# A change to a kernel

A Trainium2 kernel in Tile. Each change is traced through the code before it is run; then its result is given, and at the end why.

## The inputs

The reference program's inputs, by name, type and shape:

~~~text
x: float32 [8, 128, 64, 64]
L0_conv_off_w: float32 [27, 128, 3, 3]
L0_conv_off_b: float32 [27]
L0_conv_w: float32 [128, 128, 3, 3]
L0_conv_b: float32 [128]
L0_conv_gamma: float32 [128]
L0_conv_beta: float32 [128]
L1_conv_gate_w: float32 [4, 128]
L1_conv_gate_b: float32 [4]
L1_conv_gate_bias: float32 [4]
L1_conv_expert_w: float32 [4, 128, 128, 3, 3]
L1_conv_expert_b: float32 [4, 128]
L1_conv_shared_w: float32 [128, 128, 3, 3]
L1_conv_shared_b: float32 [128]
~~~

## The kernel

This version passes the check below. Parts that the changes do not touch are left out, as marked.

~~~python
from contextlib import ExitStack
import concourse.bass as bass
import concourse.tile as tile
from concourse import mybir
from concourse._compat import with_exitstack
from concourse.masks import make_identity
F32 = mybir.dt.float32
I32 = mybir.dt.int32
AF = mybir.ActivationFunctionType
ALU = mybir.AluOpType
AX = mybir.AxisListType
PSUM = bass.MemoryType.PSUM
DRAM = bass.MemoryType.DRAM
P = 128
H = W = 64
HW = H * W
HP = WP = H + 2
TAPS = 9
NT = HW // P
CH = 512
NCH = HW // CH
TPC = CH // P
# ... lines 23 to 28 left out
GN_EPS = 1e-5
BN_EPS = 1e-5
REACH = 2
NR = 2 * REACH + 1
T = 4
Q = T + 2 * REACH
HALF = Q * Q
NCOL = 15
NROW = H // T
NB = NROW // 2
GT = 3
NGR = NCOL // GT
M = 3 * T
WB = W + 2
ROWPAD = REACH
NQI = H + 2 * ROWPAD
XSTEP = TAPS * T
# ... lines 46 to 51 stand in the diff
PLANE = 3 * WB
ROW = 3 * PLANE
@with_exitstack
def deform_moe_conv(
    ctx: ExitStack,
# ... lines 57 to 72 left out
):
    nc = tc.nc
    B = x.shape[0]
    const = ctx.enter_context(tc.tile_pool(name="const", bufs=1))
    small = ctx.enter_context(tc.tile_pool(name="small", bufs=2))
    dram = ctx.enter_context(tc.tile_pool(name="dram", bufs=1, space=DRAM))
# ... lines 79 to 89 left out
    nhalf = const.tile([P, 1], F32, name="nhalf")
    nc.gpsimd.memset(nhalf, -0.5)
    db_sb = const.tile([P, 1], F32, name="db_sb")
    gamma_sb = const.tile([P, 1], F32, name="gamma_sb")
    beta_sb = const.tile([P, 1], F32, name="beta_sb")
    ydram = [dram.tile([P, HW], F32, name=f"yd{b}") for b in range(B)]
    ymv = const.tile([P, 2], F32, name="ymv")
    def rsqrt(dst, var, eps):
        ve = small.tile([P, 1], F32, name="ve")
        nc.vector.tensor_scalar(ve, var, eps, None, ALU.add)
        nc.gpsimd.tensor_tensor(dst, ve, nhalf, ALU.pow)
    def group_affine(ps_s, stats, scale=None, shift=None):
        mv = small.tile([P, 2], F32, name="mv")
        nc.vector.bn_aggr(mv, stats)
        pm = ps_s.tile([P, 4], F32, name="pm", tag="pss")
        nc.tensor.matmul(pm[:, 0:1], lhsT=gsel, rhs=mv[:, 0:1], start=True, stop=True)
        d = small.tile([P, 1], F32, name="d")
        nc.vector.tensor_tensor(d, mv[:, 0:1], pm[:, 0:1], ALU.subtract)
        e = small.tile([P, 1], F32, name="e")
        nc.vector.scalar_tensor_tensor(e, d, d, mv[:, 1:2], ALU.mult, ALU.add)
        pv = ps_s.tile([P, 4], F32, name="pv", tag="pss")
        nc.tensor.matmul(pv[:, 0:1], lhsT=gsel, rhs=e, start=True, stop=True)
        gm = small.tile([P, 1], F32, name="gm")
        nc.vector.tensor_tensor(gm, mv[:, 0:1], d, ALU.subtract)
        if scale is None:
            scale = small.tile([P, 1], F32, name="scale")
            shift = small.tile([P, 1], F32, name="shift")
        rsqrt(scale, pv[:, 0:1], GN_EPS)
        nc.vector.scalar_tensor_tensor(shift, gm, -1.0, scale, ALU.mult, ALU.mult)
        pooled = small.tile([P, 1], F32, name="pooled")
        nc.vector.tensor_tensor(pooled, d, scale, ALU.mult)
        return scale, shift, pooled
# ... lines 122 to 130 left out
    rowwise = [dram.tile([H, 27, W], F32, name=f"rowwise{b}") for b in range(B)]
    colwise = [dram.tile([TAPS, W, H], F32, name=f"colwise{b}") for b in range(B)]
    tables_y, tables_x = (
        [dram.tile([n], F32, name=f"tab{a}{i}") for i in range(2)]
        for a, n in (("y", (H + 2 * REACH) * GROW), ("x", NROW * JROW))
    )
    y_table, x_table = ([t[b % 2] for b in range(B)] for t in (tables_y, tables_x))
    steps = const.tile([P, NR], F32, name="steps")
    for r in range(NR):
        nc.gpsimd.memset(steps[:, r : r + 1], float(REACH - r))
# ... lines 141 to 144 left out
    most = const.tile([P, B], F32, name="most")
    pads = [const.tile([P, NQI, W], F32, name=f"pad{i}") for i in range(2)]
    count_i = const.tile([1, 1], I32, name="count_i")
    def dense():
        with ExitStack() as st:
            st.enter_context(tc.manual_schedule())
            a1 = st.enter_context(tc.tile_pool(name="d1", bufs=1))
# ... lines 152 to 161 stand in the diff
                nc.gpsimd.memset(t[:, ROWPAD + H :], 0.0)
            offw_sb = a1.tile([P, TAPS, 32], F32, name="offw_sb")
            nc.gpsimd.memset(offw_sb[:, :, 27:32], 0.0)
            offu_sb = [a1.tile([P, 3, 32], F32, name=f"offu_sb{i}") for i in range(2)]
            offb_sb = a1.tile([P, 1], F32, name="offb_sb")
# ... lines 167 to 176 left out
            for i, at in ((0, 0), (1, H - 1)):
                for half in (slice(0, W), slice(W, P)):
                    nc.gpsimd.affine_select(
                        out=nudge[half, i : i + 1], in_=nudge[half, i : i + 1],
                        compare_op=ALU.is_equal,
                        fill=0.0, base=-at, pattern=[[0, 1]], channel_multiplier=1,
                    )
            combos = [a1.tile([P, H // 2, W], F32, name=f"combo{i}") for i in range(2)]
            sides = slice(0, W), slice(W, P)
            raw_off = combos[1].rearrange("p h w -> p (h w)")[:, OFF_AT : OFF_AT + 18 * W].rearrange(
                "p (v t n) -> p v t n", v=3, t=2
            )
            space = combos[0].rearrange("p h w -> p (h w)")
            dist, mask = space[:, 0:YSTEP], space[0:W, YSTEP : 2 * YSTEP]
            early_x = space[W:P, 2 * YSTEP : 2 * YSTEP + NR * 2 * EARLY * XSTEP].rearrange(
                "p (i n) -> p i n", i=NR
            )
            x_wts = [a1.tile([P, XROW], F32, name=f"xwts{i}") for i in range(3)]
            y_wts = [a1.tile([P, T, 3, W, 3], F32, name=f"ywts{i}") for i in range(2)]
            for t in y_wts:
                nc.gpsimd.memset(t, 0.0)
            samples = [a1.tile([P, 31, 3, WB], F32, name=f"samples{i}") for i in range(2)]
            dw_sb = a1.tile([P, TAPS, P], F32, name="dw_sb")
            ystats = a1.tile([P, B, NB + 1, 6], F32, name="ystats")
            ymvs = a1.tile([P, B, 2], F32, name="ymvs")
            count_f = a1.tile([1, 1], F32, name="count_f")
# ... lines 203 to 223 stand in the diff
                    for c in range(NCH)
                ]
                for c in range(NCH):
                    nc.vector.bn_stats(stats[:, c, :], part[c])
# ... lines 228 to 253 stand in the diff
                for c in range(0, NCH, 2):
                    nc.scalar.activation(part[c], part[c], AF.Identity, bias=shift, scale=scale)
                    nc.vector.tensor_scalar(
                        part[c + 1], part[c + 1], scale, shift, ALU.mult, ALU.add
                    )
                    yield from pause(2)
                yield from pause(2)
# ... lines 261 to 264 left out
                even, odd = two[:, :, 0], two[:, :, 1]
                def combine(j):
                    lo, hi, op = (
                        (0, 2, ALU.subtract), (1, 2, ALU.add), (2, 1, ALU.subtract),
                        (1, 3, ALU.subtract),
                    )[j]
                    for half in range(2):
                        rows = [
                            pad[:, ROWPAD - 1 + H // 2 * half + i :][:, 0 : H // 2 : 2]
# ... lines 274 to 276 left out
                        nc.vector.tensor_tensor(
                            combo_of[j][:, half * n : half * n + n], *rows, op
                        )
                        yield from pause(2)
# ... lines 281 to 285 left out
                def tap(j, kx):
                    if kx == 1:
                        pcs[j] = ps_c.tile([P, CH], F32, name="pc", tag="pc")
                    lo, hi = max(0, 1 - kx), min(W, W + 1 - kx)
                    for q in range(4):
                        nc.tensor.matmul(
                            pcs[j][32 * q : 32 * q + 32].rearrange("p (h w) -> p h w", w=W)[
                                :, :, lo:hi
                            ],
                            lhsT=weight_of[j][:, kx],
                            rhs=combo_of[j][:, 8 * q : 8 * q + 8, lo + kx - 1 : hi + kx - 1],
                            start=(kx == 1), stop=(kx == 2),
                            skip_group_check=True,
# ... lines 299 to 335 stand in the diff
                turned = omc.rearrange("p w h -> p h w")
                if b:
                    nc.scalar.copy(turned, by_rows)
                else:
                    nc.scalar.copy(turned[:, 0 : H // 8], by_rows[:, 0 : H // 8])
                    nc.vector.tensor_copy(turned[:, H // 8 :], by_rows[:, H // 8 :])
                yield from pause(4)
                for j in range(4):
                    (nc.sync if b or j % 2 == 0 else nc.scalar).dma_start(
# ... lines 345 to 351 stand in the diff
                nc.vector.tensor_reduce(
                    most[:, b : b + 1], omr, AX.X, ALU.max, apply_absolute_value=True
                )
# ... lines 355 to 361 stand in the diff
                    places = [(slice(lo, hi), slice(lo + 1 - k, hi + 1 - k), k)]
                    if k == 2:
                        places.append((slice(0, 1), slice(0, 1), 0))
                    if k == 0:
                        places.append((slice(H - 1, H), slice(H - 1, H), 2))
# ... lines 367 to 380 stand in the diff
                    return bass.AP(
                        tensor=one.tensor, offset=one.offset - 1,
                        ap=[list(one.ap[0])] + [step[d] for d in dims],
                    )
                by_y, by_mask = (
                    t.rearrange("p (v j u) -> p v j u", v=3, u=3) for t in (dist[sides[0]], mask)
                )
                by_x = dist[sides[1]].rearrange("p (j u v) -> p j u v", v=3, u=3)
                for i in range(2):
                    nc.vector.tensor_scalar(
# ... lines 391 to 396 stand in the diff
                yield from pause(2)
                def tent(one, d, i, parts):
                    nc.scalar.activation(one, d, AF.Abs, bias=steps[parts, i : i + 1])
# ... lines 400 to 413 stand in the diff
                    (by_mask[:, :, W - 1, 2], raw_off[sides[0], :, 1, W - 1]),
                ):
# ... lines 416 to 429 stand in the diff
                        for c in range(2):
                            q = first + c + i - REACH - left
                            if 0 <= q < Q:
                                yield first + c, q, slot + c
                def to_table(engine, first, step, part):
                    engine.dma_start(
                        out=bass.AP(
                            tensor=x_table[b].tensor,
                            offset=x_table[b].offset + first,
                            ap=[[step, part.shape[0]], [JROW, part.shape[1]], [1, XSTEP]],
                        ),
                        in_=part,
                    )
                def store_x(i, j0, engines):
                    by_rows = work[W:P, i, j0 * XSTEP :].rearrange("p (j k) -> p j k", k=XSTEP)
                    parts = [
                        (slice(2 + c, W - 2, T), c + i, c, T * XSTEP) for c in range(T)
                    ]
                    pairs = {}
                    for w, q, slot in edges(i):
                        pairs.setdefault(w // T, []).append((w, q, slot))
# ... lines 451 to 458 left out
                def store_early(j0, engines):
                    def block(rows, tents, j):
                        return early_x[rows, tents, j * XSTEP : (j + 1) * XSTEP]
                    k = 0
                    for j in range(j0, j0 + 2):
                        at = x_table[b].offset + j * JROW
                        for c in range(T):
                            engines[k % len(engines)].dma_start(
                                out=bass.AP(
                                    tensor=x_table[b].tensor,
                                    offset=at + c * XROW + c * XSTEP,
                                    ap=[[T * XSTEP, NCOL], [XROW, NR], [1, XSTEP]],
                                ),
                                in_=block(slice(2 + c, W - 2, T), slice(0, NR), j),
                            )
                            k += 1
                        for w in (0, 1, W - 2, W - 1):
                            mine = [
                                (i, q, slot) for i in range(NR) for v, q, slot in edges(i)
                                if v == w
                            ]
                            i, q, slot = mine[0]
                            engines[k % len(engines)].dma_start(
                                out=bass.AP(
                                    tensor=x_table[b].tensor,
                                    offset=at + q * XROW + slot * XSTEP,
                                    ap=[[0, 1], [XROW, len(mine)], [1, XSTEP]],
                                ),
                                in_=block(slice(w, w + 1), slice(i, i + len(mine)), j),
                            )
                            k += 1
                def masked(i):
                    nc.vector.tensor_tensor(work[0:W, i], work[0:W, i], mask, ALU.mult)
                if b:
                    for i in range(NR):
                        yield from tent(work[:, i], dist, i, slice(0, P))
# ... lines 495 to 512 stand in the diff
                    load_y(1, k, nc.gpsimd)
                for i in range(NR):
                    store_x(i, 2 * EARLY, (nc.sync,))
            def load_y(g, k, engine):
                if g >= len(bands):
                    return
                b, j = bands[g]
                h, r = divmod(k, T)
                at = HALF * h + r * Q
                engine.dma_start(
                    out=y_wts[g % 2][at : at + NR * Q, r].rearrange("p a b c -> p (a b c)"),
                    in_=bass.AP(
                        tensor=y_table[b].tensor,
                        offset=y_table[b].offset + (2 * T * j + k) * GROW + (NR - 1) * YSTEP,
                        ap=[[GROW - YSTEP, NR], [0, Q], [1, YSTEP]],
                    ),
                )
            def load_x(g, engine, parts=((0, (NCOL + 1) * T),)):
                if g >= len(bands):
                    return
                b, j = bands[g]
                for slot, n in parts:
                    for h in range(2):
                        engine.dma_start(
                            out=x_wts[g % 3][
                                HALF * h : HALF * h + HALF, slot * XSTEP : (slot + n) * XSTEP
                            ],
                            in_=bass.AP(
                                tensor=x_table[b].tensor,
                                offset=x_table[b].offset + (2 * j + h) * JROW + slot * XSTEP,
                                ap=[[0, Q], [XROW, Q], [1, n * XSTEP]],
                            ),
                        )
            def pick(g):
                b, j = bands[g]
                for h in range(2):
                    one = pads[b % 2][:, 2 * T * j + T * h : 2 * T * j + T * h + 1, 0:1]
                    nc.vector.tensor_copy(
                        picked[g % 2][:, :, h],
                        bass.AP(
                            tensor=one.tensor, offset=one.offset,
                            ap=[list(one.ap[0]), [T, NCOL], [W, Q], [1, Q]],
                        ),
                    )
            def pixels(g):
# ... lines 558 to 564 stand in the diff
                            picked[g % 2][:, c0 + c].rearrange("p h y x -> p (h y x)"),
# ... lines 566 to 572 stand in the diff
            def weights(n):
                if n >= len(bands) * NGR:
                    return
                g, q = divmod(n, NGR)
                s = a6.tile([P, M, 3 * (GT * T + 2)], F32, name="s")
                by_x = x_wts[g % 3].rearrange("p (c m x) -> p m c x", m=M, x=3)
                by_y = y_wts[g % 2].rearrange("p r y w x -> p (r y) w x")
                main = GT * T * q
                parts = [(2 * (q == 0), main, 2 + main, GT * T)]
                if q == 0:
                    parts.append((0, NCOL * T, 0, 2))
                if q == NGR - 1:
                    parts.append((GT * T, NCOL * T + 2, W - 2, 2))
                for at, c, w, k in parts:
                    nc.vector.tensor_tensor(
                        s[:, :, 3 * at : 3 * (at + k)].rearrange("p m (c x) -> p m c x", x=3),
                        by_x[:, :, c : c + k], by_y[:, :, w : w + k], ALU.mult,
                    )
                ss[n] = s
            def sample(n):
                g, q = divmod(n, NGR)
                s, wide = ss.pop(n), 3 * width(q)
                pq = ps_q.tile([P, 2, CH], F32, name="pq")
                by_m = pq[:, :, 0 : M * wide].rearrange("p h (m k) -> p h m k", m=M)
                at = 0
                for c in range(GT * q, GT * q + GT):
                    k = 3 * (T + 2 * (c in (0, NCOL - 1)))
                    for h in range(2):
                        rows = slice(HALF * h, HALF * h + HALF)
                        nc.tensor.matmul(
                            by_m[:, h, :, at : at + k],
                            lhsT=xts[g][rows, c],
                            rhs=s[rows, :, at : at + k],
                            start=True, stop=True,
                        )
                    at += k
                t = samples[g % 2]
                one = t[:, 6:7, 0, 0:1]
                first = 0 if q == 0 else 2 + GT * T * q
                nc.scalar.copy(
                    bass.AP(
                        tensor=one.tensor, offset=one.offset + first,
                        ap=[
                            list(one.ap[0]), [M * PLANE, 2], [PLANE, M], [WB + 1, 3],
                            [1, width(q)],
                        ],
                    ),
                    by_m.rearrange("p h m (a x) -> p h m x a", x=3),
                )
                by_h = t[:, 6:30].rearrange("p (h m) x w -> p h m x w", h=2)
                if q == 0:
                    nc.vector.tensor_copy(by_h[:, :, :, 2, 1], by_m[..., 0])
                if q == NGR - 1:
                    nc.vector.tensor_copy(by_h[:, :, :, 0, W], by_m[..., wide - 1])
# ... lines 627 to 638 left out
            def conv(g):
                b, j = bands[g]
                o = 2 * T * j - 1
                spans = (
                    [(0, 7)] if j == 0 else [(o, 8)] if j < NB - 1 else [(o, 5), (o + 5, 4)]
                )
                for e, (o, n) in enumerate(spans):
                    py = ps_y.tile([P, CH], F32, name="py")[:, 0 : n * W]
                    for i in range(TAPS):
                        yy, xx = divmod(i, 3)
                        m = 3 * (o + 1 - yy - 2 * T * j + 2) + yy
                        nc.tensor.matmul(
                            py,
                            lhsT=dw_sb[:, 3 * (2 - yy) + 2 - xx],
                            rhs=samples[g % 2][:, m : m + 3 * n - 2 : 3, xx, 1 : W + 1],
                            start=(i == 0), stop=(i == TAPS - 1),
                        )
                        yield
                    y = a3.tile([P, CH], F32, name="y")[:, 0 : n * W]
# ... lines 658 to 667 stand in the diff
            nc.sync.dma_start(out=raw_w.rearrange("p k s t -> p k (s t)"), in_=off_w)
            nc.sync.dma_start(out=raw_b.rearrange("p s t -> p (s t)"), in_=off_b)
            reversed_w = offw_sb[:, :, 0:27].rearrange("p k (s t) -> p k s t", t=TAPS)
            offb_row = raw[0:1, TAPS * 30 : TAPS * 33]
            reversed_b = offb_row.rearrange("p (s t) -> p s t", t=TAPS)
            for k in range(TAPS):
                nc.scalar.copy(reversed_w[:, :, :, k], raw_w[:, :, :, TAPS - 1 - k])
            for k in range(TAPS):
                nc.scalar.copy(reversed_b[:, :, k], raw_b[:, :, TAPS - 1 - k])
# ... lines 677 to 683 left out
            def reach():
                near = a1.tile([P, B], F32, name="near")
                nc.vector.tensor_scalar(near, most, float(REACH), None, ALU.is_lt)
                pn = ps_c.tile([P, CH], F32, name="pn", tag="pc")[:, 0:B]
                nc.tensor.matmul(pn[0:1], lhsT=ones_r, rhs=near, start=True, stop=True)
                nc.vector.tensor_reduce(count_f, pn[0:1], AX.X, ALU.add)
                nc.vector.tensor_copy(count_i, count_f)
            u1, u2 = offu_sb
            nc.gpsimd.tensor_tensor(u2, offw_sb[:, 0:3], offw_sb[:, 6:9], ALU.add)
            nc.gpsimd.tensor_tensor(u1, u2, offw_sb[:, 3:6], ALU.add)
            nc.gpsimd.tensor_tensor(u2, u2, offw_sb[:, 3:6], ALU.subtract)
            for u in offu_sb:
                nc.scalar.activation(u, u, AF.Copy, scale=0.5)
# ... lines 697 to 744 stand in the diff
                    pick(2)
                if g < len(bands):
                    close(g)
                xts.pop(g - 1, None)
                if j == 1 and b:
                    nc.vector.bn_aggr(ymvs[:, b - 1], ystats[:, b - 1])
                if (b, j) == (B - 1, 1):
                    reach()
            nc.vector.bn_aggr(ymvs[:, B - 1], ystats[:, B - 1])
# ... lines 754 to 756 left out
            nc.vector.tensor_reduce(vsum, ymvs[:, :, 1], AX.X, ALU.add)
            nc.vector.bn_aggr(ymv, mstats)
            nc.vector.scalar_tensor_tensor(
                ymv[:, 1:2], vsum, 1.0 / B, ymv[:, 1:2], ALU.mult, ALU.add
            )
    def general():
        with ExitStack() as st:
            a1 = st.enter_context(tc.tile_pool(name="g1", bufs=1))
# ... lines 765 to 768 left out
            ps_s = st.enter_context(tc.tile_pool(name="ps_s", bufs=1, space=PSUM))
            ps_o = st.enter_context(tc.tile_pool(name="ps_o", bufs=1, space=PSUM))
            ps_x = st.enter_context(tc.tile_pool(name="ps_x", bufs=1, space=PSUM))
            ps_t = st.enter_context(tc.tile_pool(name="ps_t", bufs=2, space=PSUM))
# ... lines 773 to 778 left out
            pad = padded(a1, "pad")
# ... lines 780 to 786 left out
            for half in range(2):
                rows = slice(64 * half, 64 * half + 64)
# ... lines 789 to 793 left out
            for half in range(2):
                rows = slice(64 * half, 64 * half + 64)
# ... lines 796 to 818 left out
            def prepare(b, made):
# ... lines 820 to 826 left out
                scale, shift, _ = group_affine(ps_s, stats)
                for c in range(NCH):
                    part = pad[:, 1 + 8 * c : 9 + 8 * c, 1 : W + 1]
# ... lines 830 to 833 left out
                for h in range(2):
                    po = ps_o.tile([P, TH, 27], F32, name="po")
                    for c in range(TH // TPC):
                        pc = ps_o.tile([27, CH], F32, name="pc")
                        r = 8 * (h * (TH // TPC) + c)
                        for k in range(TAPS):
                            ky, kx = divmod(k, 3)
# ... lines 841 to 907 left out
            def sample(b, wts, idx, between):
                for g in range(NCH):
                    py = ps_y.tile([P, CH], F32, name="py")
                    for k in range(TAPS):
                        pt = ps_t.tile([P, TPC, P], F32, name="pt")
                        for j in range(TPC):
                            t = g * TPC + j
                            quad = gp.tile([P, 4 * P], F32, name="quad")
                            nc.gpsimd.indirect_dma_start(
                                out=quad,
                                out_offset=None,
                                in_=tables[b % 2],
                                in_offset=bass.IndirectOffsetOnAxis(ap=idx[:, t, k : k + 1], axis=0),
                            )
                            acc = ap4.tile([P, P], F32, name="acc")
                            nc.scalar.activation(
                                acc, quad[:, 0:P], AF.Copy, scale=wts[:, t, k, 0:1]
                            )
                            for s in range(1, 4):
                                nc.vector.scalar_tensor_tensor(
                                    acc, quad[:, s * P : (s + 1) * P], wts[:, t, k, s : s + 1], acc,
                                    ALU.mult, ALU.add,
                                )
                            nc.tensor.transpose(pt[:, j, :], acc, ident)
                        val = ap4.tile([P, CH], F32, name="val", bufs=2)
                        nc.scalar.copy(val, pt.rearrange("p j c -> p (j c)"))
                        nc.tensor.matmul(
                            py, lhsT=dw_sb[:, k, :], rhs=val, start=(k == 0), stop=(k == TAPS - 1)
                        )
                    y = a2.tile([P, CH], F32, name="yg")
                    nc.scalar.activation(y, py, AF.Identity, bias=db_sb)
                    nc.vector.bn_stats(ystats[:, b * NCH + g, :], y)
                    nc.sync.dma_start(out=ydram[b][:, g * CH : (g + 1) * CH], in_=y)
                    next(between, None)
                    next(between, None)
            made = {}
# ... lines 944 to 951 left out
    def layer1():
# ... lines 953 to 958 left out
        with ExitStack() as st:
            st.enter_context(tc.manual_schedule())
            b1 = st.enter_context(tc.tile_pool(name="b1", bufs=1))
            b2 = st.enter_context(tc.tile_pool(name="b2", bufs=2))
            ps_s = st.enter_context(tc.tile_pool(name="ps_s", bufs=1, space=PSUM))
            ps_m = st.enter_context(tc.tile_pool(name="ps_m", bufs=7, space=PSUM))
            NG = 4
            TR = H // 2 // NG
# ... lines 967 to 983 left out
            def load(b):
# ... lines 985 to 987 left out
                for q in range(4):
                    part = slice(q * HW // 4, (q + 1) * HW // 4)
# ... lines 990 to 1011 left out
            def prepare(b, made):
# ... lines 1013 to 1038 left out
                pv = ps_s.tile([P, 4], F32, name="pv", tag="pss")
                nc.tensor.matmul(pv[:, 0:1], lhsT=gsel, rhs=ev, start=True, stop=True)
                yield
                scale = small.tile([P, 1], F32, name="scale")
# ... lines 1043 to 1098 left out
                def transform(g, which, engine):
                    v, r = vs[g], 2 * TR * g
                    even = pad2[:, r + 2 : r + 2 * TR + 2 : 2]
                    odd = pad2[:, r + 1 : r + 2 * TR + 1 : 2]
# ... lines 1103 to 1119 left out
                for kx in range(3) if b == 0 else (slice(0, 3),):
                    part = wmix[:, :, kx]
# ... lines 1122 to 1147 left out
            made, todo = {}, []
            for _ in prepare(0, made):
                pass
            for b in range(B):
# ... lines 1152 to 1154 left out
                for g in range(NG):
                    yo = b2.tile([P, TR, 2, W], F32, name="yo")
                    part = {}
                    def collect(j, pc, g=g, b=b, yo=yo, part=part, bmix=bmix):
                        if j == 1:
                            part["t"] = b2.tile([P, TR, W], F32, name="t1")
                            nc.scalar.activation(part["t"], pc, AF.Identity, bias=bmix, scale=0.5)
                        elif j == 2:
                            for name, sign in (("s", 0.5), ("d", -0.5)):
                                part[name] = b2.tile([P, TR, W], F32, name=name + "12")
# ... lines 1165 to 1176 left out
                    def product(j, kx, pc):
                        rows = {
# ... lines 1179 to 1181 left out
                        nc.tensor.matmul(
                            pc, lhsT=us[j][:, kx], rhs=vs[g][:, rows, kx : kx + W],
# ... lines 1184 to 1188 left out
                        pcs = {j: ps_m.tile([P, TR, W], F32, name="pc") for j in order}
# ... lines 1190 to 1192 left out
                    for j in order:
                        pc = pcs.get(j)
                        if pc is None:
                            pc = ps_m.tile([P, TR, W], F32, name="pc")
# ... lines 1197 to 1214 left out
def kernel(**inputs):
# ... lines 1216 to 1223 left out
    rows = list(range(0, 18, 2)) + list(range(1, 18, 2)) + list(range(18, 27))
    taps = lambda w: w.reshape(w.shape[0], w.shape[1], 9)
# ... lines 1226 to 1260 left out
~~~

## The check

Each version is built for the chip and then run in the instruction-level simulator with its race detector on. The run must end, and the outputs must be finite and agree with the reference within bounds. A version can fail by a data race, a semaphore race, a deadlock, NaN or inf, wrong values, a read of memory that it has not written, or a refusal by the build. The simulator fills memory that was never written with NaN and refuses most reads of bytes that still belong to an earlier tile. Tile gives a tile its slot at its first write; tiles of one tag take their slots in the order in which the code first writes them, while other ready work may be reordered; a deadlock over slots is found when the kernel is built. The race detector takes semaphore waits and drains, with what follows from them, as order. Queue order serves between TensorE's matmuls and transposes, except in the row-tile case below; on another engine it does not order a compute instruction's write after an earlier compute instruction's read, whatever the distance. It also counts as data races, when nothing orders them, two engines on one PSUM bank and 32-partition quadrant, reads included; two matmuls from different row tiles of one tiling mode into one bank and quadrant; and two Pool instructions in which different Q7 cores both read or both write the same 16 partitions, the cores being counted from each operand's start partition. A wait on an engine's compute instruction covers its earlier compute instructions. Most reads of SBUF or PSUM bytes last written under another tensor's name are refused, padding included.

## Change 1, to the kernel above

~~~diff
--- before.py
+++ after.py
@@ -46,6 +46,7 @@
 YSTEP = TAPS * W
 GROW = NR * YSTEP
 EARLY = 2
+BLOCK = "block"
 OFF_AT = 16
 XROW = (NCOL + 1) * T * XSTEP
 JROW = Q * XROW
@@ -152,10 +153,9 @@
             a2 = st.enter_context(tc.tile_pool(name="d2", bufs=2))
             a3 = st.enter_context(tc.tile_pool(name="d3", bufs=2))
             a6 = st.enter_context(tc.tile_pool(name="d6", bufs=4))
-            ps_c = st.enter_context(tc.tile_pool(name="ps_c", bufs=2, space=PSUM))
-            ps_q = st.enter_context(tc.tile_pool(name="ps_q", bufs=2, space=PSUM))
+            ps_c = st.enter_context(tc.tile_pool(name="ps_c", bufs=1, space=PSUM))
+            ps_q = st.enter_context(tc.tile_pool(name="ps_q", bufs=3, space=PSUM))
             ps_y = st.enter_context(tc.tile_pool(name="ps_y", bufs=1, space=PSUM))
-            ps_t = st.enter_context(tc.tile_pool(name="ps_t", bufs=1, space=PSUM))
             picked = [a1.tile([P, NCOL, 2, Q, Q], F32, name=f"picked{i}") for i in range(2)]
             for t in pads:
                 nc.gpsimd.memset(t[:, 0:ROWPAD], 0.0)
@@ -203,21 +203,24 @@
             nc.scalar.activation(count_f, nhalf[0:1], AF.Sigmoid)
             xts, ss = {}, {}
             bands = [(b, j) for b in range(B) for j in range(NB)]
+            def pause(n):
+                for _ in range(n):
+                    yield
+            def load_image(b):
+                if b >= B:
+                    return
+                for q in range(4):
+                    rows = slice(16 * q, 16 * q + 16)
+                    nc.sync.dma_start(
+                        out=pads[b % 2][:, ROWPAD + 16 * q : ROWPAD + 16 * q + 16],
+                        in_=x[b].rearrange("c (h w) -> c h w", w=W)[:, rows],
+                    )
+                    yield from pause(4)
             def tables(b):
-                def pause(n):
-                    for _ in range(n):
-                        yield
                 if b == B:
                     return
                 pad = pads[b % 2]
-                for q in range(4):
-                    rows = slice(16 * q, 16 * q + 16)
-                    nc.sync.dma_start(
-                        out=pad[:, ROWPAD + 16 * q : ROWPAD + 16 * q + 16],
-                        in_=x[b].rearrange("c (h w) -> c h w", w=W)[:, rows],
-                    )
-                    yield from pause(5)
-                yield from pause(3)
+                yield from pause(12)
                 stats = small.tile([P, NCH, 6], F32, name="stats")
                 part = [
                     pad[:, ROWPAD + 8 * c : ROWPAD + 8 * c + 8].rearrange("p h w -> p (h w)")
@@ -228,26 +231,26 @@
                     yield from pause(2)
                 mv = small.tile([P, 2], F32, name="mv")
                 nc.vector.bn_aggr(mv, stats)
-                yield from pause(6)
+                yield BLOCK
                 pm = ps_c.tile([P, CH], F32, name="pm", tag="pc")
                 nc.tensor.matmul(pm[:, 0:1], lhsT=gsel, rhs=mv[:, 0:1], start=True, stop=True)
-                yield from pause(4)
+                yield from pause(2)
                 d = small.tile([P, 1], F32, name="d")
                 nc.vector.tensor_tensor(d, mv[:, 0:1], pm[:, 0:1], ALU.subtract)
                 ev = small.tile([P, 1], F32, name="e")
                 nc.vector.scalar_tensor_tensor(ev, d, d, mv[:, 1:2], ALU.mult, ALU.add)
                 gm = small.tile([P, 1], F32, name="gm")
                 nc.vector.tensor_tensor(gm, mv[:, 0:1], d, ALU.subtract)
-                yield from pause(3)
+                yield BLOCK
                 pv = ps_c.tile([P, CH], F32, name="pv", tag="pc")
                 nc.tensor.matmul(pv[:, 0:1], lhsT=gsel, rhs=ev, start=True, stop=True)
-                yield from pause(4)
+                yield from pause(2)
                 ve = small.tile([P, 1], F32, name="ve")
                 nc.vector.tensor_scalar(ve, pv[:, 0:1], GN_EPS, None, ALU.add)
                 yield from pause(3)
                 scale = small.tile([P, 1], F32, name="scale")
                 nc.gpsimd.tensor_tensor(scale, ve, nhalf, ALU.pow)
-                yield from pause(4)
+                yield from pause(8)
                 shift = small.tile([P, 1], F32, name="shift")
                 nc.vector.scalar_tensor_tensor(shift, gm, -1.0, scale, ALU.mult, ALU.mult)
                 yield
@@ -299,37 +302,24 @@
                         )
                 def taken(j):
                     return pcs.pop(j).rearrange("p (t w) -> p t w", w=W)
+                def block(j):
+                    yield BLOCK
+                    for kx in (1, 0, 2):
+                        tap(j, kx)
+                    yield from pause(2)
                 for j in (1, 2):
                     yield from combine(j)
-                yield from pause(2)
-                tap(1, 1)
-                tap(1, 0)
-                yield from pause(6)
-                tap(1, 2)
-                tap(2, 1)
-                yield from pause(3)
+                yield from block(1)
                 nc.scalar.activation(even, taken(1), AF.Identity, bias=offb_sb)
                 yield from combine(0)
-                yield
-                tap(2, 0)
-                tap(2, 2)
-                yield from pause(3)
+                yield from block(2)
                 m2 = taken(2)
                 nc.vector.tensor_tensor(odd, even, m2, ALU.subtract)
                 nc.vector.tensor_tensor(even, even, m2, ALU.add)
-                yield
                 yield from combine(3)
-                tap(0, 1)
-                tap(0, 0)
-                yield from pause(6)
-                tap(0, 2)
-                tap(3, 1)
-                yield from pause(3)
+                yield from block(0)
                 nc.vector.tensor_tensor(even, even, taken(0), ALU.add)
-                yield from pause(3)
-                tap(3, 0)
-                tap(3, 2)
-                yield from pause(4)
+                yield from block(3)
                 nc.vector.tensor_tensor(odd, odd, taken(3), ALU.subtract)
                 yield
                 by_rows = omr.rearrange("p (h w) -> p h w", w=W)
@@ -345,7 +335,7 @@
                         out=rowwise[b][H // 4 * j : H // 4 * (j + 1)].rearrange("h s w -> s h w"),
                         in_=omr[32 * j : 32 * j + 27].rearrange("p (h w) -> p h w", w=W),
                     )
-                    nc.gpsimd.dma_start(
+                    (nc.gpsimd if b or j % 2 == 0 else nc.sync).dma_start(
                         out=colwise[b][:, :, H // 4 * j : H // 4 * (j + 1)],
                         in_=omc[32 * j + 9 : 32 * j + 18],
                     )
@@ -355,7 +345,7 @@
                 if b == 0:
                     for g in range(2):
                         pick(g)
-                yield from pause(12)
+                yield from pause(10)
                 by_row = rowwise[b].rearrange("h (t k u) w -> h t k (u w)", t=3, k=3)
                 for k in range(3):
                     lo, hi = max(0, k - 1), min(H, H + k - 1)
@@ -367,14 +357,14 @@
                     for outs, parts, v in places:
                         nc.sync.dma_start(out=raw_off[parts, v], in_=by_row[outs, 0::2, k])
                         parts = slice(W + parts.start, W + parts.stop)
-                        nc.gpsimd.dma_start(
+                        (nc.gpsimd if b or k == 1 else nc.scalar).dma_start(
                             out=raw_off[parts, v, 0].rearrange("p (u h) -> p u h", u=3),
                             in_=colwise[b][k::3].rearrange("s w h -> w s h")[outs],
                         )
                 if b == 0:
                     for _ in pixels(0):
                         pass
-                yield from pause(24)
+                yield from pause(22)
                 def moved(side, t, *dims):
                     one = raw_off[sides[side], 0, t, 0:1]
                     step = {"v": [6 * W, 3], "j": [1, W], "u": [W + 1, 3]}
@@ -391,6 +381,10 @@
                         raw_off[:, 2 * i, 0], raw_off[:, 2 * i, 0], nudge[:, i : i + 1],
                         None, ALU.add,
                     )
+                nc.vector.tensor_copy(by_y, moved(0, 0, "v", "j", "u"))
+                nc.vector.tensor_copy(by_y[:, :, 0, 0], raw_off[sides[0], :, 0, 2 * W])
+                nc.vector.tensor_copy(by_y[:, :, W - 1, 2], raw_off[sides[0], :, 0, W - 1])
+                yield from pause(2)
                 nc.vector.tensor_copy(by_x, moved(1, 0, "j", "u", "v"))
                 nc.vector.tensor_copy(by_x[:, 0, 0], raw_off[sides[1], :, 0, 2 * W])
                 nc.vector.tensor_copy(by_x[:, W - 1, 2], raw_off[sides[1], :, 0, W - 1])
@@ -400,14 +394,14 @@
                     yield
                     nc.scalar.activation(one, one, AF.Relu, bias=1.0, scale=-1.0)
                 if b == 0:
-                    n = 2 * EARLY * XSTEP
                     for i in range(NR):
-                        for _ in tent(early_x[:, i], dist[W:P, 0:n], i, sides[1]):
-                            pass
-                nc.vector.tensor_copy(by_y, moved(0, 0, "v", "j", "u"))
-                nc.vector.tensor_copy(by_y[:, :, 0, 0], raw_off[sides[0], :, 0, 2 * W])
-                nc.vector.tensor_copy(by_y[:, :, W - 1, 2], raw_off[sides[0], :, 0, W - 1])
-                yield from pause(2)
+                        at = REACH - i
+                        d, one = dist[W:P, 0 : 2 * EARLY * XSTEP], early_x[:, i]
+                        nc.vector.tensor_scalar(one, d, -1.0, float(1 - at), ALU.mult, ALU.add)
+                        nc.vector.scalar_tensor_tensor(
+                            one, d, float(1 + at), one, ALU.add, ALU.min
+                        )
+                        nc.vector.tensor_scalar(one, one, 0.0, None, ALU.max)
                 for out_, in_ in (
                     (by_mask, moved(0, 1, "v", "j", "u")),
                     (by_mask[:, :, 0, 0], raw_off[sides[0], :, 1, 2 * W]),
@@ -416,14 +410,14 @@
                     nc.scalar.activation(out_, in_, AF.Sigmoid)
                 yield from pause(2)
                 work = a1.tile([P, NR, YSTEP], F32, name="work", tag="om")
-                def store_y():
+                def store_y(i, n):
                     nc.sync.dma_start(
                         out=bass.AP(
                             tensor=y_table[b].tensor,
-                            offset=y_table[b].offset + (NR - 1) * YSTEP,
-                            ap=[[GROW, H], [GROW - YSTEP, NR], [1, YSTEP]],
+                            offset=y_table[b].offset + i * GROW + (NR - 1 - i) * YSTEP,
+                            ap=[[GROW, H], [GROW - YSTEP, n], [1, YSTEP]],
                         ),
-                        in_=work[sides[0]],
+                        in_=work[sides[0], i : i + n],
                     )
                 def edges(i):
                     for first, slot, left in ((0, NCOL * T, 0), (W - 2, NCOL * T + 2, W - Q)):
@@ -495,18 +489,18 @@
                         yield from pause(4)
                         masked(i)
                         store_x(i, 0, (nc.sync,))
-                        yield from pause(4)
-                    store_y()
+                        yield from pause(2)
+                    store_y(0, NR)
                     return
-                store_early(0, (nc.gpsimd, nc.sync))
+                store_early(0, (nc.gpsimd, nc.gpsimd, nc.sync))
+                load_x(0, nc.gpsimd, ((0, 8 * T), (NCOL * T, 4), (8 * T, 7 * T)))
                 for i in range(NR):
                     for _ in tent(work[:, i], dist, i, slice(0, P)):
                         pass
                     masked(i)
-                load_x(0, nc.gpsimd, ((0, 8 * T), (NCOL * T, 4), (8 * T, 7 * T)))
-                store_y()
+                    store_y(i, 1)
                 for k in range(2 * T):
-                    load_y(0, k, nc.sync)
+                    load_y(0, k, nc.scalar if k % 2 else nc.sync)
                 store_early(2, (nc.gpsimd,))
                 load_x(1, nc.gpsimd)
                 for k in range(2 * T):
@@ -558,7 +552,7 @@
                 xts[g] = a2.tile([P, NCOL, P], F32, name="xt")
                 for c0 in range(0, NCOL, 4):
                     n = min(4, NCOL - c0)
-                    pt = ps_t.tile([P, 4, P], F32, name="pt")
+                    pt = ps_c.tile([P, 4, P], F32, name="pt", tag="pc")
                     for c in range(n):
                         nc.tensor.transpose(
                             pt[:, c],
@@ -566,7 +560,6 @@
                             ident,
                         )
                     nc.scalar.copy(xts[g][:, c0 : c0 + n], pt[:, 0:n])
-                    yield
                     yield
             def width(q):
                 return GT * T + 2 * (q in (0, NGR - 1))
@@ -658,10 +651,10 @@
                     nc.scalar.activation(y, py, AF.Identity, bias=db_sb)
                     nc.vector.bn_stats(ystats[:, b, j + e, :], y)
                     nc.sync.dma_start(out=ydram[b][:, o * W : (o + n) * W], in_=y)
-            LOADS = 17
+            STATS = 30
             made, later = tables(0), tables(1)
-            for _ in range(LOADS):
-                next(made)
+            for _ in load_image(0):
+                pass
             raw = combos[0].rearrange("p h w -> p (h w)")
             raw_w = raw[:, 0 : TAPS * 27].rearrange("p (k s t) -> p k s t", s=3, t=TAPS)
             raw_b = raw[0:1, TAPS * 27 : TAPS * 27 + 27].rearrange("p (s t) -> p s t", t=TAPS)
@@ -697,48 +690,57 @@
             nc.sync.dma_start(out=dw_sb, in_=dw)
             for t, src in ((db_sb, db), (gamma_sb, gamma), (beta_sb, beta)):
                 nc.sync.dma_start(out=t, in_=src)
-            for _ in range(LOADS):
-                next(later)
+            for _ in load_image(1):
+                pass
             for _ in made:
                 pass
+            for _ in range(STATS):
+                next(later)
             AHEAD = 3
             for n in range(AHEAD):
                 weights(n)
             made = later
-            CHUNKS = (2, 2, 1)
+            loads, asked = iter(()), False
+            PIXELS, BLOCKS = (0, 1, 5, 6), (3, 8)
+            def tick():
+                nonlocal asked
+                next(loads, None)
+                if not asked:
+                    asked = next(made, None) == BLOCK
             for g in range(len(bands) + 1):
                 b, j = bands[g] if g < len(bands) else (B, 0)
                 if j == NB - 2:
                     for _ in made:
                         pass
+                    asked = False
                     made = tables(b + 2) if b + 2 < B else iter(())
                 turned = pixels(g + 1) if g + 1 < len(bands) else iter(())
+                for q in range(NGR):
+                    if g < len(bands):
+                        weights(g * NGR + q + AHEAD)
+                        sample(g * NGR + q)
+                        if q == 0:
+                            load_x(g + 2, nc.gpsimd)
+                        if q in (2, 3):
+                            for k in range(T * (q - 2), T * (q - 1)):
+                                load_y(g + 2, k, nc.gpsimd)
+                    tick()
                 taps = conv(g - 1) if g else iter(())
-                calls = 0 if g == 0 else 2 * TAPS if bands[g - 1][1] == NB - 1 else TAPS
-                done = q = 0
-                for part, groups in enumerate(CHUNKS):
-                    for _ in range(groups):
-                        if g < len(bands):
-                            weights(g * NGR + q + AHEAD)
-                            sample(g * NGR + q)
-                            if q == 0:
-                                load_x(g + 2, nc.gpsimd)
-                            if q in (2, 3):
-                                for k in range(T * (q - 2), T * (q - 1)):
-                                    load_y(g + 2, k, nc.gpsimd)
-                        q += 1
-                        next(made, None)
-                    while done < calls * (part + 1) // len(CHUNKS):
-                        next(taps)
-                        if calls == TAPS or done % 2 == 0:
-                            next(turned, None)
-                        done += 1
-                        for _ in range((2 if calls <= TAPS else 1) + (done % 2 or g < NB)):
-                            next(made, None)
-                        if done == calls // 2 and g + 2 < len(bands):
+                twice = 2 if g and bands[g - 1][1] == NB - 1 else 1
+                for done, _ in enumerate(taps):
+                    part, odd = divmod(done, twice)
+                    if odd == 0 and part in PIXELS:
+                        next(turned, None)
+                    if odd == 0 and part in BLOCKS and asked:
+                        asked = False
+                        tick()
+                    for _ in range((2 if twice == 1 else 1) + (done % 2 or g < NB)):
+                        tick()
+                    if odd == 0 and part == 4:
+                        if g + 2 < len(bands):
                             pick(g + 2)
-                for _ in taps:
-                    pass
+                        if j == NB - 3:
+                            loads = load_image(b + 2)
                 for _ in turned:
                     pass
                 if g == 0:
~~~

### Trace

Step 1. Hunks in order.
- `BLOCK = "block"`: a module constant.
- Pools: `ps_c` goes from 2 to 1 buffer, `ps_q` from 2 to 3, and `ps_t` goes away.
- `pause` moves out; `load_image(b)` takes the image DMAs into `pads[b % 2]`; `tables` starts with `pause(12)`.
- Pauses before `pm` and `pv` become `yield BLOCK`.
- `block(j)` runs the three taps of one `pc`; the order of combines, taps and reads changes.
- Some b = 0 DMAs move to sync or scalar (`colwise`, `raw_off`); pauses shrink.
- `by_y` copies move before `by_x`; the early tents move to the vector engine.
- `store_y(i, n)`; `load_x(0)` moves up; `load_y(0, k)` alternates sync and scalar.
- `pt` takes tag "pc" of `ps_c`; one yield per chunk instead of two.
- Main loop: `STATS`, `tick`, `PIXELS`, `BLOCKS`; samples come before conv taps; `load_image(b + 2)` starts at `j == NB - 3`.

Step 2. PSUM space. `pq` is [P, 2, 512] fp32, two banks, so 3 × 2 = 6; `ps_c` 1; `ps_y` 1. The total is 8, and the Trainium skill's PSUM page gives 8 banks. `pt` is 4 × 128 fp32 = 2 KiB, exactly one bank. It fits.

Step 3. The single "pc" slot: can a `pt` be first written while a `pc`, `pm` or `pv` still awaits its reader in code order? That would be a deadlock: the ACT copy of `pt` would stand ahead of the ACT read of `pc`. Each holder has the form: BLOCK, matmuls, `pause(2)`, reader. After a grant, the first tick writes and yields, the second tick yields, the third reads. So two ticks are needed after the granting one.
- Part 3, `twice == 1`: done = 3 gives 2 + 1 = 3 ticks.
- Part 8, `twice == 1`, g ≥ 8: done = 8 gives 2 + 0 = 2 ticks. That is exactly enough; the reader is issued in the second.
- Part 8 with g < 8: 3 ticks.
- `twice == 2` (g = 8, 16, ...): part 3 is done = 6 and 7, 1 + 2 = 3 ticks; part 8 is done = 16 and 17, again 3.

`PIXELS` are parts 0, 1, 5, 6, outside these windows, and each `pixels` step issues its transposes and copy before yielding. NCOL = 15 gives chunks at 0, 4, 8, 12: four steps for four parts. No interleaving leaves a holder open.

Step 4. The start, where no grant is involved. `later` gets 30 nexts: 12 pauses, 8 × 2 = 16 for the statistics, BLOCK as the 29th, and the 30th issues the `pm` matmul. So `pm` is open on entering g = 0. There `taps` is empty and five `tick()` calls run in the q loop. Tick 1 is the second pause, tick 2 issues `d` from `pm` and then yields BLOCK, so `asked` is True and ticks 3 to 5 do nothing. Only then does `for _ in turned` run `pixels(1)`. The read of `pm` precedes the first `pt` of the loop. `pixels(0)` sits inside `tables(0)`, after `taken(3)`.

Step 5. The drain `for _ in made` at `j == NB - 2` ignores BLOCK. It runs at the top of an iteration, after the previous `turned` was exhausted, and in pure code order, each holder being read before the next is written. `pn` in `reach` comes at (B-1, 1), where `made` is `iter(())`. Both are harmless.

Step 6. Do the reordered combines overwrite a combo still needed? The `combo_of` line is left out. The removed code ran `combine(0)` before `tap(2, 0)`, so 0 does not share with 2. New order: combine 1, 2, taps 1, combine 0, taps 2, combine 3, taps 0, taps 3. `combine(0)` follows all taps of 1, and `combine(3)` follows all taps of 2 and precedes those of 0, as in the removed code. Each `pc` starts with `start=(kx == 1)`, covering full width, then kx 0 and 2: the zero-region rule is kept in each quadrant, and no second group is open in the same quadrant.

Step 7. `m2` is the only PSUM input in `tensor_tensor(odd, even, m2, ...)`. Two PSUM inputs would read the second as zeros; here `even` is a view of SBUF data used the same way before.

Step 8. The early tents. `at = REACH - i` equals `steps[:, i]`. First 1 − at − d, then min(d + 1 + at, that) = 1 − |d + at|, then max with 0. This matches Abs and Relu. Inputs `dist[W:P]` and `early_x` both start at partition 64, the same quadrant, so the VectorE hazard of differing start quadrants does not arise. `early_x` spans columns 1152 to 1872 of 2048, clear of `dist`, and the first instruction writes `one` before it is read. `by_x` is written in front of it.

Step 9. `by_y` moved up: both nudge instructions on `raw_off[:, 2 * i, 0]` cover all partitions and precede it. It writes `dist` partitions 0 to 63, `by_x` 64 to 127. No byte is disturbed.

Step 10. `store_y(i, n)`. The old address for tent i was (NR−1)·YSTEP + i·(GROW−YSTEP) = (NR−1−i)·YSTEP + i·GROW, the new offset. The five pieces for b = 0 cover what one DMA did, each after `masked(i)`. `load_y(0, k)` follows all five; Tile tracks the DRAM tile, so the second queue needs no queue order. `load_x(0)` moves ahead of the `work` tents but still follows `store_early(0)`, and no x-table store stood between the two places.

Step 11. Moved DMAs: plain copies with equal dtype and a contiguous last dim, legal on sync and scalar. `colwise` pieces are 9 × 64 runs, far below 65,535 descriptors.

Step 12. Could `load_image(b + 2)` overwrite `pads[b % 2]` too soon? At j = 5, part 4, `pick(g + 2)` picks band 7, the last of image b, and `loads` is set after it. The DMAs are issued on later ticks, so the write follows the pick in the trace and Tile gives the wait. The fourth DMA needs the 13th next: parts 5 to 8 give at least 10 ticks, and the q loop at j = 6 gives five more, while `tables(b + 2)` spends 12 pauses before `bn_stats`. The loads come before the statistics.

Step 13. Sampling all of g before conv(g−1): `samples[g % 2]` was last read by conv(g−2), one iteration earlier; conv(g−1) reads the other buffer. With AHEAD = 3 and four `s` slots, `weights(n+3)` reuses the slot of n−1, already sampled. At q = 2 the weights belong to g+1, so `load_y(g+2)` overwrites a finished `y_wts`. `pq` row tiles 0 and 64 write separate banks, and a slot is reused only after its readers.

Step 14. Weighing. The riskiest access is the first `pt` write into the one "pc" slot; the tightest case, part 8 with two ticks at g ≥ 8, is closed by `yield from pause(2)` against `(2 if twice == 1 else 1)`. The remaining doubt lies in left-out lines such as `combo_of` and `close`. The forecast is a pass.

Verdict before the run: it passes the check (chance of passing: 84 in 100).

### Result

The version passed the check.

## Why change 1 passed

A near version deadlocked:

~~~text
DeadlockException: Deadlock detected!
Tile pt_585 (needed by I-586, InstMatmult from kernel.py::551) is waiting for a slot of tag 'pc' of pool 'ps_c' (bufs=1); all of that tag's slots are held by pm_582.
If the tiles on a line above must be live at the same time, raise bufs= for their tag or give some of them another tag.
  line 1253, in kernel: with _tile.TileContext(nc) as tc:
~~~

From that version to this one:

~~~diff
--- before.py
+++ after.py
@@ -97,5 +97,7 @@
     ymv = const.tile([P, 2], F32, name="ymv")
     def rsqrt(dst, var, eps):
-        nc.vector.tensor_scalar(dst, var, eps, -0.5, ALU.add, ALU.pow)
+        ve = small.tile([P, 1], F32, name="ve")
+        nc.vector.tensor_scalar(ve, var, eps, None, ALU.add)
+        nc.gpsimd.tensor_tensor(dst, ve, nhalf, ALU.pow)
     def group_affine(ps_s, stats, scale=None, shift=None):
         mv = small.tile([P, 2], F32, name="mv")
@@ -230,8 +232,8 @@
                 mv = small.tile([P, 2], F32, name="mv")
                 nc.vector.bn_aggr(mv, stats)
-                yield from pause(6)
+                yield BLOCK
                 pm = ps_c.tile([P, CH], F32, name="pm", tag="pc")
                 nc.tensor.matmul(pm[:, 0:1], lhsT=gsel, rhs=mv[:, 0:1], start=True, stop=True)
-                yield from pause(4)
+                yield from pause(2)
                 d = small.tile([P, 1], F32, name="d")
                 nc.vector.tensor_tensor(d, mv[:, 0:1], pm[:, 0:1], ALU.subtract)
@@ -240,10 +242,14 @@
                 gm = small.tile([P, 1], F32, name="gm")
                 nc.vector.tensor_tensor(gm, mv[:, 0:1], d, ALU.subtract)
-                yield from pause(3)
+                yield BLOCK
                 pv = ps_c.tile([P, CH], F32, name="pv", tag="pc")
                 nc.tensor.matmul(pv[:, 0:1], lhsT=gsel, rhs=ev, start=True, stop=True)
-                yield from pause(4)
+                yield from pause(2)
+                ve = small.tile([P, 1], F32, name="ve")
+                nc.vector.tensor_scalar(ve, pv[:, 0:1], GN_EPS, None, ALU.add)
+                yield from pause(3)
                 scale = small.tile([P, 1], F32, name="scale")
-                rsqrt(scale, pv[:, 0:1], GN_EPS)
+                nc.gpsimd.tensor_tensor(scale, ve, nhalf, ALU.pow)
+                yield from pause(8)
                 shift = small.tile([P, 1], F32, name="shift")
                 nc.vector.scalar_tensor_tensor(shift, gm, -1.0, scale, ALU.mult, ALU.mult)
~~~

The single `pc` slot could most easily have broken. `pm`, `pv`, the tap products and `pt` share it with `bufs=1`. Under `manual_schedule`, a `pt` first written while another holder's reader comes later in the code cannot get the slot if that reader stands on its engine behind work that needs this `pt`.

The 30 nexts of `later` are 12 pauses, 16 for the statistics, one `yield BLOCK` and one that issues the `pm` matmul. The second tick of g = 0 reads `pm` into `d` and stops at the next BLOCK. Only then does `for _ in turned` write `pt`. Later grants fall in parts 3 and 8, outside `PIXELS`, and bring at least the two further ticks that `yield from pause(2)` needs.

The near version had `yield from pause(6)` there. Its 12 + 16 + 6 = 34 yields put the `pm` matmul at the 35th next, which is the fifth tick of g = 0 (30 + 5). Its reader was still behind `pause(4)` when `pixels(1)` wrote `pt`. That matches the message: `pt_585` waits while `pm_582` holds the slot; that this is the g = 0 pair is likely from the count. The rule comes from the message, the check's slot wording and the order that `manual_schedule` keeps.

The trace in hindsight. The forecast was right. Steps 3 and 4 decided it; step 4 follows the place where the near version most likely stopped, while step 14 ranked part 8 at g ≥ 8 as tightest. Two reasons given in the trace do not hold, though its forecast does. Step 3 explains the deadlock by ACT order, but only `taken(1)` is read on ACT: `pm`, `pv` and the other tap products are read on `nc.vector`, and the near version deadlocked over `pm`. Step 14's tightest case is not the tightest: after part 8 no `pt` is first written before part 0 of the next iteration, behind five more ticks of the q loop, while a grant in part 3 has only the ticks of parts 3 and 4, five at g ≥ 8, before part 5. The recounts agree: eight banks, 30 nexts, two extra ticks at least, columns 1152 to 1872, the 13th next for the fourth image DMA. Step 7 rests on the left-out line that makes `two`, and step 6 infers buffer sharing from the removed order because `combo_of` is left out. The pass settles for the simulator the doubt in step 14 about the left-out lines; it settles nothing about the chip.

To carry over. When interleaved generators are made to share a one-buffer PSUM tag, count the nexts from each first write to its reader, the start-up and the empty-`taps` iteration included, and check that no other holder's first write falls between.
